# A change to a kernel

A Trainium2 kernel in raw Bass. Each change is traced through the code before it is run; then its result is given, and at the end why.

## The inputs

From the reference program:

~~~python
kernel_name = 'mk_flamingo_gated_d1_seqx_r8_d92ec9'
~~~

The reference program's inputs, by name, type and shape:

~~~text
x: float32 [4, 256, 512]
ctx_4096: float32 [4, 1601, 512]
g_xattn: float32 [1]
g_ffn: float32 [1]
L0_xattn_Wq: float32 [512, 4096]
L0_xattn_bq: float32 [4096]
L0_xattn_Wkv: float32 [512, 2048]
L0_xattn_bkv: float32 [2048]
L0_xattn_Wo: float32 [4096, 512]
L0_xattn_bo: float32 [512]
L0_ffn_W_base: float32 [512, 512]
L0_ffn_b_base: float32 [512]
L0_ffn_W_router: float32 [8, 512]
L0_ffn_A_stack: float32 [8, 16, 512]
L0_ffn_B_stack: float32 [8, 512, 16]
~~~

## The kernel

This version passes the check below. Parts that the changes do not touch are left out, as marked.

~~~python
import concourse.bass as bass
from concourse import mybir
from contextlib import ExitStack
F32 = mybir.dt.float32
F32R = mybir.dt.float32r
U32 = mybir.dt.uint32
ALU = mybir.AluOpType
ACT = mybir.ActivationFunctionType
AX = mybir.AxisListType
BATCH, TOK, DM = 4, 256, 512
HEADS, KVH, HD = 32, 8, 128
GQ = HEADS // KVH
KEYS = 1601
P = 128
SCALE = float(HD) ** -0.5
EPS = 1e-5
EXPERTS, RANK = 8, 16
LORA_SCALE = 32.0 / RANK
NT = BATCH * TOK // P
DC = DM // P
KT = -(-KEYS // P)
TAIL = KEYS - (KT - 1) * P
KEYS_E = KEYS + KEYS % 2
CW = 402
CHUNKS = [(c * CW, min(CW, KEYS_E - c * CW), min(CW, KEYS - c * CW)) for c in range(4)]
BANK = 512
DMA_SCRATCH = 16640
NSTEP = KVH * BATCH * 2
PG = 8
def keys_in(kt):
    return P if kt < KT - 1 else TAIL
def step_units():
    count = dict(O=0, T=0, P=0, S=0)
    units = []
    for kind in "STSSTSTPOTPTPSSSTTPSPTPOTSSSTSPTPPTSPSTSSTPPP":
        i = count[kind]
        count[kind] += 1
        units.append(("S", i // 4, i % 4) if kind == "S" else (kind, i))
    return units
def act_units():
    units = []
    count = dict(T=0, E=0, F=0)
    for kind in "TTTETTFTTTETFTETFTTTEFN":
        units.append((kind, count.get(kind, 0)))
        if kind in count:
            count[kind] += 1
    return units
def dve_units():
    units = []
    count = dict(A=0, T=0, M=0)
    for kind in "TMMTMMTTTMAITMMTMTTMMMMTTTMMMMTANL":
        units.append((kind, count.get(kind, 0)))
        if kind in count:
            count[kind] += 1
    return units
def build(nc, x, ctxt, g_xattn, g_ffn, Wq, bq, Wkv, bkv, Wo, bo, W_base, b_base, W_router,
          A_stack, B_stack, out):
    es = ExitStack()
    q_dram = nc.dram_tensor("q_scratch", (HEADS, P, BATCH * TOK), F32, kind="Internal").ap()
    k_dram = nc.dram_tensor("k_scratch", (BATCH * KVH, P, KEYS), F32, kind="Internal").ap()
    v_dram = nc.dram_tensor("v_scratch", (BATCH * KVH, P, KT * HD), F32, kind="Internal").ap()
    top = [DMA_SCRATCH]
    def sb(name, shape, dt=F32, at=None):
        size = 4
        for s in shape[1:]:
            size *= s
        at = top[0] if at is None else at
        at = -(-at // 32) * 32
        top[0] = at + size
        return nc.alloc_sbuf_tensor_at(name, list(shape), dt, offset=at)
    def sem(name):
        return es.enter_context(nc.semaphore(name))
    ident = sb("ident", [P, P])
# ... lines 74 to 77 left out
    stats = sb("stats", [P, NT, 6])
    mv = sb("mv", [P, NT, 2])
    veps = sb("veps", [P, NT])
    rstd = sb("rstd", [P, NT])
    WbT = sb("WbT", [P, DC, DM])
    RAT = sb("RAT", [P, DC, EXPERTS + EXPERTS * RANK])
    BT = sb("BT", [EXPERTS * RANK, DM])
# ... lines 85 to 88 left out
    z_ctx = top[0]
# ... lines 90 to 133 left out
    qh = [[sb(f"q_hi{i}", [P, 2 * TOK], F32R, at=max(top[0], z_end) if i == 0 else None),
           sb(f"q_lo{i}", [P, 2 * TOK], F32R)] for i in range(2)]
    acc = sb("acc", [P, NT, DM])
    bo_bc = sb("bo_bc", [P, DM], at=z_ctx)
    bb_bc = sb("bb_bc", [P, DM])
    gates = sb("gates", [P, 2])
    tg = sb("tanh_gates", [P, 2])
    iota_e = sb("iota_e", [P, EXPERTS])
    xr = sb("x_res", [P, NT, DM])
    f_y = [sb(f"f_y{i}", [P, DM]) for i in range(2)]
    f_x1 = [sb(f"f_x1_{i}", [P, DM]) for i in range(4)]
    z_f = top[0]
    f_xn = [sb(f"f_xn{i}", [P, DM], at=z_f if i == 0 else None) for i in range(2)]
    f_xT = [sb(f"f_xT{i}", [P, DC, P]) for i in range(2)]
    f_o = [sb(f"f_o{i}", [P, DM]) for i in range(2)]
    f_hc = [sb(f"f_hc{i}", [P, P]) for i in range(2)]
    f_hT = [sb(f"f_hT{i}", [P, P]) for i in range(2)]
    f_sm = [sb(f"f_small{i}", [P, 96]) for i in range(2)]
    f_ix = [sb(f"f_index{i}", [P, 8], U32) for i in range(2)]
    assert top[0] <= z_stage
    psum = es.enter_context(nc.psum_tensor("psum", [P, 8 * BANK], F32))
    def bank(i, w=BANK):
        return psum[:, i * BANK:i * BANK + w]
# ... lines 157 to 191 left out
    v_ev = sem("v_evacuated")
    v_st = [sem(f"v_stored{i}") for i in range(2)]
    pad = sem("pad_cleared")
    acc_0 = sem("acc_cleared")
    split_go = sem("split_may_start")
    k_ld = sem("k_loaded")
    v_ld = sem("v_loaded")
# ... lines 199 to 214 left out
    t_mm = sem("prob_transposed")
# ... lines 216 to 225 left out
    o_add = sem("o_accumulated")
    fx_ld = sem("ffn_inputs_loaded")
    g_rdy = sem("gates_ready")
    fv = sem("ffn_vector_steps")
    f_var = sem("ffn_var_ready")
    f_rstd = sem("ffn_rstd_ready")
    f_xn_s = sem("ffn_xn_ready")
    f_tr = sem("ffn_xT_transposed")
    f_xT_s = sem("ffn_xT_ready")
    f_ra = sem("ffn_router_and_a_ready")
    f_nm = sem("ffn_router_neg_max")
    f_ex = sem("ffn_router_exp")
    f_hc_s = sem("ffn_expert_hidden_ready")
    f_ht = sem("ffn_hidden_transposed")
    f_hT_s = sem("ffn_hT_ready")
    f_out = sem("ffn_product_ready")
    f_fin = sem("ffn_tile_ready")
    f_st = [sem(f"out_stored{i}") for i in range(2)]
    def need(eng, s, value):
        if isinstance(value, int) and value <= 0:
            return
        eng.wait_ge(s, value)
    def product(o, a, b, first, last):
        nc.tensor.matmul(o, a[1], b[0], start=first, stop=False)
        nc.tensor.matmul(o, a[0], b[1], start=False, stop=False)
        return nc.tensor.matmul(o, a[0], b[0], start=False, stop=last)
    def f32(ap):
        return ap.bitcast(F32)
    WQ_V = Wq.rearrange("(k p) n -> p k n", p=P)
    WKV_V = Wkv.rearrange("(k p) n -> k p n", p=P)
    X_V = x.rearrange("b (t p) n -> p (b t) n", p=P)
    OUT_V = out.rearrange("b (t p) n -> (b t) p n", p=P)
    VB = v_dram.rearrange("(b g) p (t d) -> b p t g d", b=BATCH, d=HD)
    Q_B = q_dram.rearrange("h d (b t) -> h d b t", b=BATCH)
    PE_UNITS, ACT_UNITS, DVE_UNITS = step_units(), act_units(), dve_units()
    FFN_GROUPS = DC + 3
    def ffn_group(n):
        if n < DC:
            return ([ffn_raw[:, n, k * P:(k + 1) * P] for k in range(DC)], P, P,
                    WbT[:, :, n * P:(n + 1) * P])
        if n == DC:
            return ([A_raw[:, k * P:(k + 1) * P] for k in range(DC)], P, P,
                    RAT[:, :, EXPERTS:EXPERTS + P])
        if n == DC + 1:
            return ([R_raw[:, k * P:(k + 1) * P] for k in range(DC)], P, EXPERTS, RAT[:, :, 0:EXPERTS])
        return ([B_raw[:, c, :] for c in range(DC)], P, P, BT[:, :].rearrange("p (c n) -> p c n", c=DC))
    block = es.enter_context(nc.Block())
    @block.sync
    def _(sp):
        for i in range(2):
            sp.dma_start(xn[:, 4 * i:4 * i + 4, :], X_V[:, 4 * i:4 * i + 4, :]).then_inc(x_ld[i], 16)
        def load_wq(g, hh):
            sp.dma_start(wq_raw[hh][:, :, :], WQ_V[:, :, bass.ds(g * GQ * HD + hh * HD, HD)])\
              .then_inc(wq_ld[hh], 16)
        for hh in range(GQ):
            load_wq(0, hh)
        def q_round(g, last):
            for hh in range(GQ):
                if not last:
                    sp.wait_ge(wq_split, GQ * g + hh + 1)
                    load_wq(g + 1, hh)
                sp.wait_ge(q_ev, 2 * (GQ * g + hh) + 2)
                sp.dma_start(q_dram[bass.ds(GQ * g + hh, 1), :, :].rearrange("a p n -> (a p) n"),
                             q_stage[hh % 2][:, :]).then_inc(q_st[hh % 2], 16)
        def load_ctx(b):
            sp.dma_start(ctx_raw[:, 0:KT - 1, :],
                         ctxt[bass.ds(b, 1), 0:(KT - 1) * P, :].rearrange("a (t p) n -> p (a t) n", p=P))\
              .then_inc(ctx_ld, 16)
            sp.dma_start(ctx_raw[0:TAIL, KT - 1, :],
                         ctxt[bass.ds(b, 1), (KT - 1) * P:KEYS, :].rearrange("a p n -> (a p) n"))\
              .then_inc(ctx_tail_ld, 16)
# ... lines 297 to 302 left out
        def store_v(b, kt):
            n = keys_in(kt)
            sp.wait_ge(v_ev, 2 * (KT * b + kt + 1))
            sp.dma_start(VB[bass.ds(b, 1), 0:n, kt, :, :].rearrange("a p g d -> p (a g) d"),
                         v_stage[kt % 2][0:n, :].rearrange("p (g d) -> p g d", d=HD))\
              .then_inc(v_st[kt % 2], 16)
        def kv_round(b, first, last):
            if not first:
                for kt in range(KT):
                    store_v(b - 1, kt)
            if not last:
                sp.wait_ge(c_t, KT * (b + 1))
                load_ctx(b + 1)
            for h in range(KVH):
                sp.wait_ge(k_ev, 4 * (KVH * b + h + 1))
                sp.dma_start(k_dram[bass.ds(b * KVH + h, 1), :, :].rearrange("a p n -> (a p) n"),
                             k_stage[h % 2][:, :]).then_inc(k_st[h % 2], 16)
# ... lines 320 to 326 left out
        def load_k(i, g, b):
            need(sp, k_split, i)
            sp.dma_start(k_raw[:, :], k_dram[bass.ds(b * KVH + g, 1), :, :].rearrange("a p n -> (a p) n"))\
              .then_inc(k_ld, 16)
        def load_v(i, g, b):
            need(sp, v_split, i)
            src = v_dram[bass.ds(b * KVH + g, 1), :, :].rearrange("a p n -> (a p) n")
            sp.dma_start(v_raw[:, 0:KT - 1, :], src[:, 0:(KT - 1) * HD].rearrange("p (t d) -> p t d", d=HD))\
              .then_inc(v_ld, 16)
            sp.dma_start(v_raw[0:TAIL, KT - 1, :], src[0:TAIL, (KT - 1) * HD:KT * HD]).then_inc(vt_ld, 16)
        def load_q(n, g, b, j):
            need(sp, q_split, n - 1)
            sp.dma_start(q_raw[j][:, :, :],
                         Q_B[bass.ds(GQ * g + 2 * j, 2), :, b, :].rearrange("h d t -> d h t"))\
              .then_inc(q_ld[j], 16)
        def load_wo(g):
            need(sp, wo_split, g)
            sp.dma_start(wo_raw[:, :, :], Wo[bass.ds(g * GQ * HD, GQ * HD), :]
                         .rearrange("(h d) n -> d h n", d=HD)).then_inc(wo_ld, 16)
        def a_loads(g, first):
            for b in range(BATCH):
                i = BATCH * g + b
                load_k(i, g, b)
                load_q(2 * i, g, b, 0)
                if b == 1:
                    load_wo(g)
                load_q(2 * i + 1, g, b, 1)
                if first and b == 0:
                    for kt in range(KT):
                        store_v(BATCH - 1, kt)
                    sp.wait_ge(v_st[0], 16 * BATCH * ((KT + 1) // 2))
                    sp.wait_ge(v_st[1], 16 * BATCH * (KT // 2))
                load_v(i, g, b)
        a_loads(0, True)
        with sp.Fori(1, KVH) as g:
            a_loads(g, False)
        sp.wait_ge(t_mm, (KT + 1) * NSTEP)
        sp.dma_start(xr[:, :, :], X_V).then_inc(fx_ld, 16)
        sp.dma_start(bo_bc[:, :], bo.partition_broadcast(P)).then_inc(fx_ld, 16)
        sp.dma_start(bb_bc[:, :], b_base.partition_broadcast(P)).then_inc(fx_ld, 16)
        sp.dma_start(gates[:, 0:1], g_xattn.partition_broadcast(P)).then_inc(fx_ld, 16)
        sp.dma_start(gates[:, 1:2], g_ffn.partition_broadcast(P)).then_inc(fx_ld, 16)
        for t in range(NT):
            sp.wait_ge(f_fin, t + 1)
            sp.dma_start(OUT_V[t], f_o[t % 2][:, :]).then_inc(f_st[t % 2], 16)
        for i in range(2):
            sp.wait_ge(f_st[i], 16 * NT // 2)
    @block.gpsimd
    def _(pool):
        pool.memset(ident[:, :], 0.0).then_inc(id_rdy, 1)
        pool.memset(half_neg[:, :], -0.5).then_inc(cst, 1)
        pool.wait_ge(id_rdy, 1)
# ... lines 379 to 381 left out
        for i in range(2):
            pool.wait_ge(x_var, i + 1)
            sl = slice(4 * i, 4 * i + 4)
            pool.tensor_tensor(rstd[:, sl], veps[:, sl], half_neg[:, sl], ALU.pow).then_inc(x_rstd, 1)
        def split(raw, hi, lo, hi_s, n, split_s):
            pool.sem_inc(split_go, 1)
            pool.tensor_scalar(hi, raw, 1.0, 0.0, ALU.mult, ALU.add).then_inc(hi_s, 1)
            pool.wait_ge(hi_s, n + 1)
            pool.tensor_tensor(lo, raw, f32(hi), ALU.subtract).then_inc(split_s, 1)
        def q_round(g, first):
            for hh in range(GQ):
                h = GQ * g + hh
                pool.wait_ge(wq_ld[hh], 16 * (g + 1))
                if not first:
                    pool.wait_ge(q_mm, 2 * (h - GQ + 1))
                split(wq_raw[hh][:, :, :], wq[hh][0][:, :, :], wq[hh][1][:, :, :], wq_hi_s, h, wq_split)
# ... lines 398 to 401 left out
        for i in range(2):
            for part in kh[i]:
                pool.memset(f32(part[:, KEYS:KEYS_E]), 0.0).then_inc(pad, 1)
        pool.memset(acc[:, :, :], 0.0).then_inc(acc_0, 1)
        def a_splits(g, first):
            for b in range(BATCH):
                i = BATCH * g + b
                pool.wait_ge(k_ld, 16 * (i + 1))
                if not first or i >= 2:
                    pool.wait_ge(s_mm, 24 * (i - 1))
                split(k_raw[:, :], kh[b % 2][0][:, 0:KEYS], kh[b % 2][1][:, 0:KEYS], k_hi_s, i, k_split)
                for j in range(2):
                    n = 2 * i + j
                    if b == 1 and j == 1:
                        pool.wait_ge(wo_ld, 16 * (g + 1))
                        if not first:
                            pool.wait_ge(o_mm, 2 * PG * g)
                        else:
                            pool.wait_ge(v_mm, 2 * KT * BATCH)
                        split(wo_raw[:, :, :], wo[0][:, :, :], wo[1][:, :, :], wo_hi_s, g, wo_split)
                    pool.wait_ge(q_ld[j], 16 * (i + 1))
                    if not first or n >= 2:
                        pool.wait_ge(s_mm, 12 * (n - 1))
                    split(q_raw[j][:, :, :].rearrange("p h t -> p (h t)"), qh[j][0][:, :],
                          qh[j][1][:, :], q_hi_s, n, q_split)
                pool.wait_ge(v_ld, 16 * (i + 1))
                pool.wait_ge(vt_ld, 16 * (i + 1))
                if first and b == 1:
                    pool.wait_ge(v_mm, 2 * KT * BATCH)
                if not first or i >= 2:
                    pool.wait_ge(pv_mm, KT * (2 * i - 2))
                hi, lo = vh[b % 2]
                full = slice(0, KT - 1)
                pool.sem_inc(split_go, 1)
                pool.tensor_scalar(hi[:, full, :], v_raw[:, full, :], 1.0, 0.0, ALU.mult, ALU.add)\
                    .then_inc(v_hi_s, 1)
                pool.tensor_scalar(hi[0:TAIL, KT - 1, :], v_raw[0:TAIL, KT - 1, :], 1.0, 0.0,
                                   ALU.mult, ALU.add).then_inc(v_hi_s, 1)
                pool.wait_ge(v_hi_s, 2 * i + 2)
                pool.tensor_tensor(lo[:, full, :], v_raw[:, full, :], f32(hi[:, full, :]), ALU.subtract)
                pool.tensor_tensor(lo[0:TAIL, KT - 1, :], v_raw[0:TAIL, KT - 1, :],
                                   f32(hi[0:TAIL, KT - 1, :]), ALU.subtract).then_inc(v_split, 1)
        a_splits(0, True)
        with pool.Fori(1, KVH) as g:
            a_splits(g, False)
        pool.wait_ge(t_mm, (KT + 1) * NSTEP)
        pool.iota(iota_e[:, :], [[1, EXPERTS]], base=0, channel_multiplier=0,
                  allow_small_or_imprecise_dtypes=True).then_inc(g_rdy, 1)
        for t in range(NT):
            pool.wait_ge(f_var, t + 1)
            pool.tensor_tensor(rstd[:, t:t + 1], veps[:, t:t + 1], half_neg[:, t:t + 1], ALU.pow)\
                .then_inc(f_rstd, 1)
    @block.scalar
    def _(act):
        act.dma_start(bias_rows[0:HEADS, :], bq.rearrange("(h d) -> h d", d=HD)).then_inc(bias_ld, 16)
        act.dma_start(bias_rows[HEADS:HEADS + KVH, :], bkv[0:KVH * HD].rearrange("(h d) -> h d", d=HD))\
# ... lines 458 to 461 left out
        for c in range(DC):
            act.dma_start(B_raw[:, c, :].rearrange("p (e r) -> p e r", r=RANK),
                          B_stack[:, c * P:(c + 1) * P, :].rearrange("e p r -> p e r")).then_inc(ffn_ld, 16)
        act.dma_start(bv_bc[:, :], bkv[KVH * HD:2 * KVH * HD].partition_broadcast(P)).then_inc(bv_ld, 16)
        act.wait_ge(b_mm, 1)
        act.activation(bqT[:, :], bank(4, HEADS), ACT.Copy, scale=SCALE).then_inc(b_rdy, 1)
        act.activation(bkT[:, :], bank(4)[:, HEADS:HEADS + KVH], ACT.Copy).then_inc(b_rdy, 1)
        for t in range(NT):
            act.wait_ge(xT_mm, t + 1)
# ... lines 471 to 486 left out
        def ctx_hi(b, kt):
            n = keys_in(kt)
            act.wait_ge(c_t, KT * b + kt + 1)
            act.activation(ctxT[0][:, :, kt * P:kt * P + n],
                           bank(6 + kt % 2).rearrange("p (k t) -> p k t", k=DC)[:, :, 0:n], ACT.Copy)\
               .then_inc(c_hi, 1)
        def kv_round(b, first):
            for kt in range(KT):
                ctx_hi(b, kt)
            for h in range(KVH):
                if not first or h >= 2:
                    act.wait_ge(k_st[h % 2], 16 * (4 * b + h // 2))
                for c, (at, _, valid) in enumerate(CHUNKS):
                    act.wait_ge(k_mm, 4 * (KVH * b + h) + c + 1)
                    act.activation(k_stage[h % 2][:, at:at + valid], bank(c, valid), ACT.Identity,
                                   bias=bkT[:, h:h + 1]).then_inc(k_ev, 1)
# ... lines 503 to 508 left out
        def a_step(n, s, has_s, has_m):
            m = n - 1
            par = s % 2
            for kind, i in ACT_UNITS:
                if kind == "T" and has_m:
                    act.wait_ge(t_mm, (KT + 1) * m + i + 1)
                    if i < KT:
                        rows_n = keys_in(i)
                        need(act, pv_mm, KT * m + (i - 2 if i else 0))
                        act.activation(pT[i % 3][0][0:rows_n, :], bank(4 + i % 2)[0:rows_n, :], ACT.Copy)\
                           .then_inc(pt_hi, 1)
                    else:
                        need(act, o_nrm, m)
                        act.activation(r_bc[:, :], bank(4 + i % 2), ACT.Copy).then_inc(r_cp, 1)
                elif kind == "E" and has_s:
                    if i == 0 and (not isinstance(n, int) or n >= 2):
                        act.wait_ge(t_mm, (KT + 1) * (n - 1))
                        act.wait_ge(rs_s, n - 1)
                    act.wait_ge(nm_s, 4 * n + i + 1)
                    act.activation(prob[par][i][:, 0:3 * CW].rearrange("p (c n) -> p c n", c=3),
                                   psum[:, 0:3 * BANK].rearrange("p (c n) -> p c n", c=3)[:, :, 0:CW],
                                   ACT.Exp, bias=nmax[:, i % 2, :], accum_out=rows[:, par, i, 0:1])\
                       .then_inc(ex_a, 1)
                elif kind == "F" and has_s:
                    act.activation(prob[par][i][:, 3 * CW:KEYS], bank(3, KEYS - 3 * CW), ACT.Exp,
                                   bias=nmax[:, i % 2, :], accum_out=rows[:, par, i, 1:2])\
                       .then_inc(ex_b, 1)
                elif kind == "N" and has_m:
                    act.wait_ge(o_nrm, m + 1)
                    need(act, o_mm, 2 * m)
                    act.activation(oT[0][:, :], o_f[:, :], ACT.Copy).then_inc(o_hi_s, 1)
        for s in range(PG):
            a_step(s, s, True, s > 0)
        with act.Fori(1, KVH) as g:
            for s in range(PG):
                a_step(PG * g + s, s, True, True)
        a_step(NSTEP, 0, False, True)
        act.wait_ge(fx_ld, 80)
        act.activation(tg[:, :], gates[:, :], ACT.Tanh).then_inc(g_rdy, 1)
        for t in range(NT + 2):
            if t < NT:
                p = t % 2
                act.wait_ge(f_tr, t + 1)
                act.activation(f_xT[p][:, :, :].rearrange("p k t -> p (k t)"), bank(5 + p), ACT.Copy)\
                   .then_inc(f_xT_s, 1)
            if 1 <= t <= NT:
                u = t - 1
                p = u % 2
                act.wait_ge(f_nm, u + 1)
                act.activation(f_sm[p][:, 8:16], bank(p, EXPERTS), ACT.Exp, bias=f_sm[p][:, 0:1],
                               accum_out=f_sm[p][:, 1:2]).then_inc(f_ex, 1)
                act.wait_ge(f_ht, u + 1)
                act.activation(f_hT[p][:, :], bank(7, P), ACT.Copy).then_inc(f_hT_s, 1)
    @block.vector
    def _(dve):
        for i in range(2):
            dve.wait_ge(x_ld[i], 16)
            for t in range(4 * i, 4 * i + 4):
                dve.bn_stats(stats[:, t, :], xn[:, t, :]).then_inc(x_stat, 1)
            for t in range(4 * i, 4 * i + 4):
                dve.wait_ge(x_stat, 5 * i + 4 * i + 4 if i else 4)
                dve.bn_aggr(mv[:, t, :], stats[:, t, :]).then_inc(x_stat, 1)
            dve.wait_ge(x_stat, 9 * i + 8)
            dve.tensor_scalar(veps[:, 4 * i:4 * i + 4], mv[:, 4 * i:4 * i + 4, 1], EPS, None, ALU.add)\
# ... lines 573 to 576 left out
        def xt_lo(t):
            dve.wait_ge(xT_hi_s, t + 1)
            sl = slice(t * P, (t + 1) * P)
            dve.tensor_tensor(xT[1][:, :, sl], bank(6 + t % 2).rearrange("p (k t) -> p k t", k=DC),
                              f32(xT[0][:, :, sl]), ALU.subtract).then_inc(xT_lo_s, 1)
        for t in range(NT):
            dve.wait_ge(x_rstd, t // 4 + 1)
# ... lines 584 to 615 left out
        def ctx_lo(b, kt):
            n = keys_in(kt)
            sl = slice(kt * P, kt * P + n)
            dve.wait_ge(c_hi, KT * b + kt + 1)
            dve.tensor_tensor(ctxT[1][:, :, sl],
                              bank(6 + kt % 2).rearrange("p (k t) -> p k t", k=DC)[:, :, 0:n],
                              f32(ctxT[0][:, :, sl]), ALU.subtract).then_inc(c_lo, 1)
        def v_evac(b, kt, first):
            n = keys_in(kt)
            if not first or kt >= 2:
                dve.wait_ge(v_st[kt % 2], 16 * ((KT + 1 - kt % 2) // 2 * b + kt // 2))
            for half in range(2):
                sl = slice(half * BANK, (half + 1) * BANK)
                dve.wait_ge(v_mm, 2 * (KT * b + kt) + half + 1)
                dve.tensor_tensor(v_stage[kt % 2][0:n, sl], bank(4 + half)[0:n, :], bv_bc[0:n, sl],
                                  ALU.add).then_inc(v_ev, 1)
# ... lines 632 to 642 left out
        def a_step(n, s, has_s, has_m, has_o):
            m = n - 1
            par = s % 2
            for kind, i in DVE_UNITS:
                if kind == "A" and has_o:
                    mo = n - 2
                    t = 2 * (((s - 2) % PG) // 2) + i
                    dve.wait_ge(o_mm, 2 * mo + i + 1)
                    need(dve, o_add, 2 * (mo - 1) + i + 1)
                    dve.tensor_tensor(acc[:, t, :], bank(7), acc[:, t, :], ALU.add)\
                       .then_inc(o_add, 1)
                elif kind == "I" and has_m:
                    dve.wait_ge(ex_b, 4 * (m + 1))
                    dve.tensor_tensor(rsum[:, :], rows[:, 1 - par, :, 0], rows[:, 1 - par, :, 1],
                                      ALU.add).then_inc(rs_s, 1)
                    dve.wait_ge(rs_s, m + 1)
                    need(dve, t_mm, (KT + 1) * m)
                    dve.reciprocal(rinv[:, :], rsum[:, :]).then_inc(ri_s, 1)
                elif kind == "T" and has_m:
                    rows_n = keys_in(i)
                    dve.wait_ge(pt_hi, KT * m + i + 1)
                    dve.tensor_tensor(pT[i % 3][1][0:rows_n, :], bank(4 + i % 2)[0:rows_n, :],
                                      f32(pT[i % 3][0][0:rows_n, :]), ALU.subtract).then_inc(pt_lo, 1)
                elif kind == "N" and has_m:
                    dve.wait_ge(pv_mm, KT * (m + 1))
                    dve.wait_ge(r_cp, m + 1)
                    need(dve, o_split, m)
                    dve.tensor_tensor(o_f[:, :], bank(6), r_bc[:, :], ALU.mult).then_inc(o_nrm, 1)
                elif kind == "L" and has_m:
                    dve.wait_ge(o_hi_s, m + 1)
                    dve.tensor_tensor(oT[1][:, :], o_f[:, :], f32(oT[0][:, :]), ALU.subtract)\
                       .then_inc(o_split, 1)
                elif kind == "M" and has_s:
                    qt, part = i // 4, i % 4
                    q = 4 * n + qt
                    if part == 0:
                        need(dve, nm_s, q - 1)
                        dve.wait_ge(s_mm, 3 * q + 1)
                        dve.tensor_reduce(mx[:, qt % 2, 0:1],
                                          psum[:, 0:2 * BANK].rearrange("p (c n) -> p c n", c=2)[:, :, 0:CW],
                                          AX.XY, ALU.max).then_inc(mx_s, 1)
                    elif part < 3:
                        c = part + 1
                        dve.wait_ge(s_mm, 3 * q + c)
                        dve.tensor_reduce(mx[:, qt % 2, part:part + 1], bank(c, CHUNKS[c][2]), AX.X,
                                          ALU.max).then_inc(mx_s, 1)
                    else:
                        dve.wait_ge(mx_s, 3 * q + 3)
                        need(dve, ex_b, q - 1)
                        dve.tensor_reduce(nmax[:, qt % 2, :], mx[:, qt % 2, :], AX.X, ALU.max,
                                          negate=True).then_inc(nm_s, 1)
        dve.wait_ge(acc_0, 1)
        for s in range(PG):
            a_step(s, s, True, s > 0, s > 1)
        with dve.Fori(1, KVH) as g:
            for s in range(PG):
                a_step(PG * g + s, s, True, True, True)
        a_step(NSTEP, 0, False, True, True)
        a_step(NSTEP + 1, 1, False, False, True)
        count = [0]
        def step(ins):
            count[0] += 1
            ins.then_inc(fv, 1)
            dve.wait_ge(fv, count[0])
        dve.wait_ge(o_add, 2 * NSTEP)
        dve.wait_ge(fx_ld, 80)
        dve.wait_ge(g_rdy, 2)
        for t in range(NT + 2):
            if t < NT:
                p = t % 2
                x1 = f_x1[t % 4]
                step(dve.tensor_tensor(f_y[p][:, :], acc[:, t, :], bo_bc[:, :], ALU.add))
                step(dve.scalar_tensor_tensor(x1[:, :], f_y[p][:, :], tg[:, 0:1], xr[:, t, :],
                                              ALU.mult, ALU.add))
                step(dve.bn_stats(stats[:, t, :], x1[:, :]))
                step(dve.bn_aggr(mv[:, t, :], stats[:, t, :]))
                dve.tensor_scalar(veps[:, t:t + 1], mv[:, t, 1:2], EPS, None, ALU.add).then_inc(f_var, 1)
                dve.wait_ge(f_rstd, t + 1)
                need(dve, f_tr, t - 1)
                dve.tensor_scalar(f_xn[p][:, :], x1[:, :], mv[:, t, 0:1], rstd[:, t:t + 1],
                                  ALU.subtract, ALU.mult).then_inc(f_xn_s, 1)
            if 1 <= t <= NT:
                u = t - 1
                p = u % 2
                sm = f_sm[p]
                pa = bank(p, EXPERTS + P)
                dve.wait_ge(f_ra, u + 1)
                dve.tensor_reduce(sm[:, 0:1], pa[:, 0:EXPERTS], AX.X, ALU.max, negate=True).then_inc(f_nm, 1)
                dve.wait_ge(f_ex, u + 1)
                step(dve.reciprocal(sm[:, 2:3], sm[:, 1:2]))
                step(dve.tensor_scalar(sm[:, 16:24], sm[:, 8:16], sm[:, 2:3], None, ALU.mult))
                step(dve.max(sm[:, 24:32], sm[:, 16:24]))
                step(dve.max_index(f_ix[p][:, :], sm[:, 24:32], sm[:, 16:24]))
                step(dve.tensor_copy(sm[:, 32:34], f_ix[p][:, 0:2]))
                step(dve.tensor_tensor(sm[:, 3:4], sm[:, 24:25], sm[:, 25:26], ALU.add))
                step(dve.reciprocal(sm[:, 4:5], sm[:, 3:4]))
                step(dve.tensor_scalar(sm[:, 34:36], sm[:, 24:26], sm[:, 4:5], LORA_SCALE,
                                       ALU.mult, ALU.mult))
                step(dve.tensor_scalar(sm[:, 40:48], iota_e[:, :], sm[:, 32:33], sm[:, 34:35],
                                       ALU.is_equal, ALU.mult))
                step(dve.tensor_scalar(sm[:, 48:56], iota_e[:, :], sm[:, 33:34], sm[:, 35:36],
                                       ALU.is_equal, ALU.mult))
                step(dve.tensor_tensor(sm[:, 56:64], sm[:, 40:48], sm[:, 48:56], ALU.add))
                need(dve, f_ht, u - 1)
                dve.tensor_tensor(f_hc[p][:, :].rearrange("p (e r) -> p e r", r=RANK),
                                  pa[:, EXPERTS:EXPERTS + P].rearrange("p (e r) -> p e r", r=RANK),
                                  sm[:, 56:64].unsqueeze(2).to_broadcast([P, EXPERTS, RANK]),
                                  ALU.mult).then_inc(f_hc_s, 1)
            if t >= 2:
                u = t - 2
                p = u % 2
                dve.wait_ge(f_out, u + 1)
                step(dve.tensor_tensor(f_y[p][:, :], bank(2 + u % 3), bb_bc[:, :], ALU.add))
                if u >= 2:
                    dve.wait_ge(f_st[p], 16 * (u // 2))
                dve.scalar_tensor_tensor(f_o[p][:, :], f_y[p][:, :], tg[:, 1:2], f_x1[u % 4][:, :],
                                         ALU.mult, ALU.add).then_inc(f_fin, 1)
                dve.wait_ge(f_fin, u + 1)
    @block.tensor
    def _(pe):
        pe.wait_ge(id_rdy, 2)
        pe.wait_ge(bias_ld, 32)
        nb = HEADS + KVH
        nc.tensor.transpose(bank(4, nb), bias_rows[:, :], ident[0:nb, 0:nb]).then_inc(b_mm, 1)
        for t in range(NT):
            pe.wait_ge(xn_rdy, t + 1)
            need(pe, xT_lo_s, t - 1)
            for k in range(DC):
                last = nc.tensor.transpose(bank(6 + t % 2)[:, k * P:(k + 1) * P],
                                           xn[:, t, k * P:(k + 1) * P], ident[:, :])
            last.then_inc(xT_mm, 1)
        pe.wait_ge(xT_lo_s, NT)
        def ffn_transposes(n):
            if n == 0:
                pe.wait_ge(ffn_ld, 16 * (3 + DC))
                pe.wait_ge(b_rdy, 2)
            need(pe, f_ev, n - 1)
            sources, ro, co, _ = ffn_group(n)
            for k, src in enumerate(sources):
                last = nc.tensor.transpose(bank(4 + n % 2)[0:ro, k * P:k * P + co], src,
                                           ident[0:co, 0:co])
            last.then_inc(f_mm, 1)
# ... lines 785 to 826 left out
        def k_chunk(b, h, c, first):
            at, w_, _ = CHUNKS[c]
            if not first:
                pe.wait_ge(k_ev, 4 * (KVH * b + h) + c - 3)
            for k in range(DC):
                last = product(bank(c, w_), [w[:, k, h * HD:(h + 1) * HD] for w in wk],
                               [a[:, k, at:at + w_] for a in ctxT], k == 0, k == DC - 1)
            last.then_inc(k_mm, 1)
        def k_heads(b):
            pe.wait_ge(c_lo, KT * (b + 1))
            for h in range(KVH):
                for c in range(len(CHUNKS)):
                    k_chunk(b, h, c, False)
        done = 0
        for c, (at, w_, valid) in enumerate(CHUNKS):
# ... lines 842 to 865 left out
        def a_step(g, n, s, has_s, has_m, has_o):
            m = n - 1
            i_m = ((s - 1) % PG) // 2
            for unit in PE_UNITS:
# ... lines 870 to 911 left out
                elif unit[0] == "S" and has_s:
# ... lines 913 to 927 left out
                    if c >= 1:
                        last.then_inc(s_mm, 1)
        pe.wait_ge(pad, 6)
        pe.wait_ge(v_ev, 2 * KT * BATCH)
# ... lines 932 to 934 left out
            for s in range(PG):
                a_step(g, PG * g + s, s, True, True, True)
        a_step(KVH, NSTEP, 0, False, True, True)
        a_step(KVH, NSTEP + 1, 1, False, False, True)
        for t in range(NT + 1):
            if t < NT:
                p = t % 2
                pe.wait_ge(f_xn_s, t + 1)
                need(pe, f_xT_s, t - 1)
                if t == 0:
                    pe.wait_ge(o_add, 2 * NSTEP)
                for k in range(DC):
                    last = nc.tensor.transpose(bank(5 + p)[:, k * P:(k + 1) * P],
                                               f_xn[p][:, k * P:(k + 1) * P], ident[:, :])
                last.then_inc(f_tr, 1)
                pe.wait_ge(f_xT_s, t + 1)
                need(pe, f_hc_s, t - 1)
                for k in range(DC):
                    last = nc.tensor.matmul(bank(p, EXPERTS + P), f_xT[p][:, k, :], RAT[:, k, :],
                                            start=k == 0, stop=k == DC - 1)
                last.then_inc(f_ra, 1)
                if t >= 3:
                    pe.wait_ge(f_fin, t - 2)
                for k in range(DC):
                    nc.tensor.matmul(bank(2 + t % 3), f_xT[p][:, k, :], WbT[:, k, :],
                                     start=k == 0, stop=False)
            if t >= 1:
                u = t - 1
                p = u % 2
                pe.wait_ge(f_hc_s, u + 1)
                need(pe, f_hT_s, u)
                nc.tensor.transpose(bank(7, P), f_hc[p][:, :], ident[:, :]).then_inc(f_ht, 1)
                pe.wait_ge(f_hT_s, u + 1)
                nc.tensor.matmul(bank(2 + u % 3), f_hT[p][:, :], BT[:, :], start=False, stop=True)\
                    .then_inc(f_out, 1)
    es.close()
_INS = ["x", "ctx_4096", "g_xattn", "g_ffn", "L0_xattn_Wq", "L0_xattn_bq", "L0_xattn_Wkv",
        "L0_xattn_bkv", "L0_xattn_Wo", "L0_xattn_bo", "L0_ffn_W_base", "L0_ffn_b_base",
        "L0_ffn_W_router", "L0_ffn_A_stack", "L0_ffn_B_stack"]
_OUT = ((4, 256, 512), "float32")
def kernel(**inputs):
# ... lines 976 to 981 left out
    for name in _INS:
        a = _np.ascontiguousarray(inputs[name])
        arrays[f"in_{name}"] = a
        args.append(nc.dram_tensor(f"in_{name}", a.shape, _mybir.dt.from_np(a.dtype), kind="ExternalInput").ap())
    shape, dtype = _OUT
    args.append(nc.dram_tensor("out", shape, _mybir.dt.from_np(_np.dtype(dtype)), kind="ExternalOutput").ap())
# ... lines 988 to 991 left out
~~~

## The check

Each version is built for the chip and then run in the instruction-level simulator with its race detector on. The run must end, and the outputs must be finite and agree with the reference within bounds. A version can fail by a data race, a semaphore race, a deadlock, NaN or inf, wrong values, a read of memory that it has not written, or a refusal by the build. The simulator fills memory that was never written with NaN and refuses most reads of bytes that still belong to an earlier tile. The race detector takes semaphore waits and drains, with what follows from them, as order. Queue order serves between TensorE's matmuls and transposes, except in the row-tile case below; on another engine it does not order a compute instruction's write after an earlier compute instruction's read, whatever the distance. It also counts as data races, when nothing orders them, two engines on one PSUM bank and 32-partition quadrant, reads included; two matmuls from different row tiles of one tiling mode into one bank and quadrant; and two Pool instructions in which different Q7 cores both read or both write the same 16 partitions, the cores being counted from each operand's start partition. A wait on an engine's compute instruction covers its earlier compute instructions. Most reads of SBUF or PSUM bytes last written under another tensor's name are refused, padding included.

## Change 1, to the kernel above

~~~diff
--- before.py
+++ after.py
@@ -134,14 +134,15 @@
     qh = [[sb(f"q_hi{i}", [P, 2 * TOK], F32R, at=max(top[0], z_end) if i == 0 else None),
            sb(f"q_lo{i}", [P, 2 * TOK], F32R)] for i in range(2)]
     acc = sb("acc", [P, NT, DM])
-    bo_bc = sb("bo_bc", [P, DM], at=z_ctx)
-    bb_bc = sb("bb_bc", [P, DM])
+    bb_bc = sb("bb_bc", [P, DM], at=z_ctx)
     gates = sb("gates", [P, 2])
     tg = sb("tanh_gates", [P, 2])
     iota_e = sb("iota_e", [P, EXPERTS])
     xr = sb("x_res", [P, NT, DM])
-    f_y = [sb(f"f_y{i}", [P, DM]) for i in range(2)]
+    assert top[0] <= z_ctx + 4 * 4 * KEYS
+    tgbb = sb("tanh_gate_b_base", [P, DM])
     f_x1 = [sb(f"f_x1_{i}", [P, DM]) for i in range(4)]
+    f_x1b = [sb(f"f_x1_bias{i}", [P, DM]) for i in range(4)]
     z_f = top[0]
     f_xn = [sb(f"f_xn{i}", [P, DM], at=z_f if i == 0 else None) for i in range(2)]
     f_xT = [sb(f"f_xT{i}", [P, DC, P]) for i in range(2)]
@@ -192,7 +193,7 @@
     v_ev = sem("v_evacuated")
     v_st = [sem(f"v_stored{i}") for i in range(2)]
     pad = sem("pad_cleared")
-    acc_0 = sem("acc_cleared")
+    acc_0 = sem("acc_holds_bias")
     split_go = sem("split_may_start")
     k_ld = sem("k_loaded")
     v_ld = sem("v_loaded")
@@ -227,12 +228,17 @@
     fx_ld = sem("ffn_inputs_loaded")
     g_rdy = sem("gates_ready")
     fv = sem("ffn_vector_steps")
+    f_x1_s = sem("ffn_x1_ready")
+    f_x1b_s = sem("ffn_x1_bias_ready")
     f_var = sem("ffn_var_ready")
     f_rstd = sem("ffn_rstd_ready")
     f_xn_s = sem("ffn_xn_ready")
     f_tr = sem("ffn_xT_transposed")
     f_xT_s = sem("ffn_xT_ready")
     f_ra = sem("ffn_router_and_a_ready")
+    f_idx = sem("ffn_top_index_ready")
+    f_place = sem("ffn_top_place_ready")
+    f_top1 = sem("ffn_top_one_weight_ready")
     f_nm = sem("ffn_router_neg_max")
     f_ex = sem("ffn_router_exp")
     f_hc_s = sem("ffn_expert_hidden_ready")
@@ -357,15 +363,16 @@
                     sp.wait_ge(v_st[0], 16 * BATCH * ((KT + 1) // 2))
                     sp.wait_ge(v_st[1], 16 * BATCH * (KT // 2))
                 load_v(i, g, b)
+        for t in range(NT):
+            sp.dma_start(acc[:, t, :], bo.partition_broadcast(P)).then_inc(acc_0, 16)
         a_loads(0, True)
         with sp.Fori(1, KVH) as g:
             a_loads(g, False)
-        sp.wait_ge(t_mm, (KT + 1) * NSTEP)
-        sp.dma_start(xr[:, :, :], X_V).then_inc(fx_ld, 16)
-        sp.dma_start(bo_bc[:, :], bo.partition_broadcast(P)).then_inc(fx_ld, 16)
-        sp.dma_start(bb_bc[:, :], b_base.partition_broadcast(P)).then_inc(fx_ld, 16)
+        sp.wait_ge(t_mm, (KT + 1) * (NSTEP - 1))
         sp.dma_start(gates[:, 0:1], g_xattn.partition_broadcast(P)).then_inc(fx_ld, 16)
         sp.dma_start(gates[:, 1:2], g_ffn.partition_broadcast(P)).then_inc(fx_ld, 16)
+        sp.dma_start(xr[:, :, :], X_V).then_inc(fx_ld, 16)
+        sp.dma_start(bb_bc[:, :], b_base.partition_broadcast(P)).then_inc(fx_ld, 16)
         for t in range(NT):
             sp.wait_ge(f_fin, t + 1)
             sp.dma_start(OUT_V[t], f_o[t % 2][:, :]).then_inc(f_st[t % 2], 16)
@@ -402,7 +409,6 @@
         for i in range(2):
             for part in kh[i]:
                 pool.memset(f32(part[:, KEYS:KEYS_E]), 0.0).then_inc(pad, 1)
-        pool.memset(acc[:, :, :], 0.0).then_inc(acc_0, 1)
         def a_splits(g, first):
             for b in range(BATCH):
                 i = BATCH * g + b
@@ -444,13 +450,17 @@
         a_splits(0, True)
         with pool.Fori(1, KVH) as g:
             a_splits(g, False)
-        pool.wait_ge(t_mm, (KT + 1) * NSTEP)
+        pool.wait_ge(t_mm, (KT + 1) * (NSTEP - 1))
         pool.iota(iota_e[:, :], [[1, EXPERTS]], base=0, channel_multiplier=0,
                   allow_small_or_imprecise_dtypes=True).then_inc(g_rdy, 1)
         for t in range(NT):
             pool.wait_ge(f_var, t + 1)
             pool.tensor_tensor(rstd[:, t:t + 1], veps[:, t:t + 1], half_neg[:, t:t + 1], ALU.pow)\
                 .then_inc(f_rstd, 1)
+            pool.wait_ge(f_x1_s, t + 1)
+            need(pool, f_fin, t - 3)
+            pool.tensor_tensor(f_x1b[t % 4][:, :], f_x1[t % 4][:, :], tgbb[:, :], ALU.add)\
+                .then_inc(f_x1b_s, 1)
     @block.scalar
     def _(act):
         act.dma_start(bias_rows[0:HEADS, :], bq.rearrange("(h d) -> h d", d=HD)).then_inc(bias_ld, 16)
@@ -543,22 +553,25 @@
             for s in range(PG):
                 a_step(PG * g + s, s, True, True)
         a_step(NSTEP, 0, False, True)
-        act.wait_ge(fx_ld, 80)
+        act.wait_ge(fx_ld, 64)
         act.activation(tg[:, :], gates[:, :], ACT.Tanh).then_inc(g_rdy, 1)
-        for t in range(NT + 2):
-            if t < NT:
-                p = t % 2
-                act.wait_ge(f_tr, t + 1)
-                act.activation(f_xT[p][:, :, :].rearrange("p k t -> p (k t)"), bank(5 + p), ACT.Copy)\
-                   .then_inc(f_xT_s, 1)
-            if 1 <= t <= NT:
-                u = t - 1
-                p = u % 2
-                act.wait_ge(f_nm, u + 1)
-                act.activation(f_sm[p][:, 8:16], bank(p, EXPERTS), ACT.Exp, bias=f_sm[p][:, 0:1],
-                               accum_out=f_sm[p][:, 1:2]).then_inc(f_ex, 1)
-                act.wait_ge(f_ht, u + 1)
-                act.activation(f_hT[p][:, :], bank(7, P), ACT.Copy).then_inc(f_hT_s, 1)
+        def xT_copy(t):
+            p = t % 2
+            act.wait_ge(f_tr, t + 1)
+            act.activation(f_xT[p][:, :, :].rearrange("p k t -> p (k t)"), bank(5 + p), ACT.Copy)\
+               .then_inc(f_xT_s, 1)
+        xT_copy(0)
+        xT_copy(1)
+        for t in range(1, NT + 1):
+            u = t - 1
+            p = u % 2
+            act.wait_ge(f_nm, u + 1)
+            act.activation(f_sm[p][:, 8:16], bank(p, EXPERTS), ACT.Exp, bias=f_sm[p][:, 0:1],
+                           accum_out=f_sm[p][:, 1:2]).then_inc(f_ex, 1)
+            if t + 1 < NT:
+                xT_copy(t + 1)
+            act.wait_ge(f_ht, u + 1)
+            act.activation(f_hT[p][:, :], bank(7, P), ACT.Copy).then_inc(f_hT_s, 1)
     @block.vector
     def _(dve):
         for i in range(2):
@@ -691,73 +704,89 @@
                         need(dve, ex_b, q - 1)
                         dve.tensor_reduce(nmax[:, qt % 2, :], mx[:, qt % 2, :], AX.X, ALU.max,
                                           negate=True).then_inc(nm_s, 1)
-        dve.wait_ge(acc_0, 1)
+        dve.wait_ge(acc_0, 16 * NT)
         for s in range(PG):
             a_step(s, s, True, s > 0, s > 1)
         with dve.Fori(1, KVH) as g:
             for s in range(PG):
                 a_step(PG * g + s, s, True, True, True)
         a_step(NSTEP, 0, False, True, True)
-        a_step(NSTEP + 1, 1, False, False, True)
         count = [0]
         def step(ins):
             count[0] += 1
             ins.then_inc(fv, 1)
             dve.wait_ge(fv, count[0])
+        def norm_stats(t):
+            x1 = f_x1[t % 4]
+            need(dve, f_x1b_s, t - 3)
+            dve.scalar_tensor_tensor(x1[:, :], acc[:, t, :], tg[:, 0:1], xr[:, t, :],
+                                     ALU.mult, ALU.add).then_inc(f_x1_s, 1)
+            dve.wait_ge(f_x1_s, t + 1)
+            step(dve.bn_stats(stats[:, t, :], x1[:, :]))
+            step(dve.bn_aggr(mv[:, t, :], stats[:, t, :]))
+            dve.tensor_scalar(veps[:, t:t + 1], mv[:, t, 1:2], EPS, None, ALU.add).then_inc(f_var, 1)
+        def norm_apply(t):
+            dve.wait_ge(f_rstd, t + 1)
+            need(dve, f_tr, t - 1)
+            dve.tensor_scalar(f_xn[t % 2][:, :], f_x1[t % 4][:, :], mv[:, t, 0:1], rstd[:, t:t + 1],
+                              ALU.subtract, ALU.mult).then_inc(f_xn_s, 1)
+        def router_max(t):
+            dve.wait_ge(f_ra, t + 1)
+            dve.tensor_reduce(f_sm[t % 2][:, 0:1], bank(t % 2, EXPERTS), AX.X, ALU.max, negate=True)\
+               .then_inc(f_nm, 1)
+        def router(t):
+            p = t % 2
+            sm = f_sm[p]
+            dve.wait_ge(f_ex, t + 1)
+            step(dve.reciprocal(sm[:, 2:3], sm[:, 1:2]))
+            step(dve.tensor_scalar(sm[:, 16:24], sm[:, 8:16], sm[:, 2:3], None, ALU.mult))
+            step(dve.max(sm[:, 24:32], sm[:, 16:24]))
+            dve.max_index(f_ix[p][:, :], sm[:, 24:32], sm[:, 16:24]).then_inc(f_idx, 1)
+            step(dve.tensor_tensor(sm[:, 3:4], sm[:, 24:25], sm[:, 25:26], ALU.add))
+            dve.wait_ge(f_idx, t + 1)
+            dve.tensor_copy(sm[:, 32:34], f_ix[p][:, 0:2]).then_inc(f_place, 1)
+            step(dve.reciprocal(sm[:, 4:5], sm[:, 3:4]))
+            step(dve.tensor_scalar(sm[:, 34:36], sm[:, 24:26], sm[:, 4:5], LORA_SCALE,
+                                   ALU.mult, ALU.mult))
+            dve.wait_ge(f_place, t + 1)
+            dve.tensor_scalar(sm[:, 40:48], iota_e[:, :], sm[:, 32:33], sm[:, 34:35],
+                              ALU.is_equal, ALU.mult).then_inc(f_top1, 1)
+            step(dve.tensor_scalar(sm[:, 48:56], iota_e[:, :], sm[:, 33:34], sm[:, 35:36],
+                                   ALU.is_equal, ALU.mult))
+            dve.wait_ge(f_top1, t + 1)
+            step(dve.tensor_tensor(sm[:, 56:64], sm[:, 40:48], sm[:, 48:56], ALU.add))
+            need(dve, f_ht, t - 1)
+            dve.tensor_tensor(f_hc[p][:, :].rearrange("p (e r) -> p e r", r=RANK),
+                              bank(p, EXPERTS + P)[:, EXPERTS:].rearrange("p (e r) -> p e r", r=RANK),
+                              sm[:, 56:64].unsqueeze(2).to_broadcast([P, EXPERTS, RANK]),
+                              ALU.mult).then_inc(f_hc_s, 1)
+        def finish(t):
+            dve.wait_ge(f_out, t + 1)
+            dve.wait_ge(f_x1b_s, t + 1)
+            if t >= 2:
+                dve.wait_ge(f_st[t % 2], 16 * (t // 2))
+            dve.scalar_tensor_tensor(f_o[t % 2][:, :], bank(2 + t % 3), tg[:, 1:2], f_x1b[t % 4][:, :],
+                                     ALU.mult, ALU.add).then_inc(f_fin, 1)
+        dve.wait_ge(fx_ld, 64)
+        dve.wait_ge(g_rdy, 2)
+        norm_stats(0)
+        step(dve.tensor_scalar(tgbb[:, :], bb_bc[:, :], tg[:, 1:2], None, ALU.mult))
+        norm_apply(0)
+        norm_stats(1)
+        norm_apply(1)
+        a_step(NSTEP + 1, 1, False, False, True)
         dve.wait_ge(o_add, 2 * NSTEP)
-        dve.wait_ge(fx_ld, 80)
-        dve.wait_ge(g_rdy, 2)
-        for t in range(NT + 2):
-            if t < NT:
-                p = t % 2
-                x1 = f_x1[t % 4]
-                step(dve.tensor_tensor(f_y[p][:, :], acc[:, t, :], bo_bc[:, :], ALU.add))
-                step(dve.scalar_tensor_tensor(x1[:, :], f_y[p][:, :], tg[:, 0:1], xr[:, t, :],
-                                              ALU.mult, ALU.add))
-                step(dve.bn_stats(stats[:, t, :], x1[:, :]))
-                step(dve.bn_aggr(mv[:, t, :], stats[:, t, :]))
-                dve.tensor_scalar(veps[:, t:t + 1], mv[:, t, 1:2], EPS, None, ALU.add).then_inc(f_var, 1)
-                dve.wait_ge(f_rstd, t + 1)
-                need(dve, f_tr, t - 1)
-                dve.tensor_scalar(f_xn[p][:, :], x1[:, :], mv[:, t, 0:1], rstd[:, t:t + 1],
-                                  ALU.subtract, ALU.mult).then_inc(f_xn_s, 1)
-            if 1 <= t <= NT:
-                u = t - 1
-                p = u % 2
-                sm = f_sm[p]
-                pa = bank(p, EXPERTS + P)
-                dve.wait_ge(f_ra, u + 1)
-                dve.tensor_reduce(sm[:, 0:1], pa[:, 0:EXPERTS], AX.X, ALU.max, negate=True).then_inc(f_nm, 1)
-                dve.wait_ge(f_ex, u + 1)
-                step(dve.reciprocal(sm[:, 2:3], sm[:, 1:2]))
-                step(dve.tensor_scalar(sm[:, 16:24], sm[:, 8:16], sm[:, 2:3], None, ALU.mult))
-                step(dve.max(sm[:, 24:32], sm[:, 16:24]))
-                step(dve.max_index(f_ix[p][:, :], sm[:, 24:32], sm[:, 16:24]))
-                step(dve.tensor_copy(sm[:, 32:34], f_ix[p][:, 0:2]))
-                step(dve.tensor_tensor(sm[:, 3:4], sm[:, 24:25], sm[:, 25:26], ALU.add))
-                step(dve.reciprocal(sm[:, 4:5], sm[:, 3:4]))
-                step(dve.tensor_scalar(sm[:, 34:36], sm[:, 24:26], sm[:, 4:5], LORA_SCALE,
-                                       ALU.mult, ALU.mult))
-                step(dve.tensor_scalar(sm[:, 40:48], iota_e[:, :], sm[:, 32:33], sm[:, 34:35],
-                                       ALU.is_equal, ALU.mult))
-                step(dve.tensor_scalar(sm[:, 48:56], iota_e[:, :], sm[:, 33:34], sm[:, 35:36],
-                                       ALU.is_equal, ALU.mult))
-                step(dve.tensor_tensor(sm[:, 56:64], sm[:, 40:48], sm[:, 48:56], ALU.add))
-                need(dve, f_ht, u - 1)
-                dve.tensor_tensor(f_hc[p][:, :].rearrange("p (e r) -> p e r", r=RANK),
-                                  pa[:, EXPERTS:EXPERTS + P].rearrange("p (e r) -> p e r", r=RANK),
-                                  sm[:, 56:64].unsqueeze(2).to_broadcast([P, EXPERTS, RANK]),
-                                  ALU.mult).then_inc(f_hc_s, 1)
+        for t in range(1, NT + 2):
+            if t + 1 < NT:
+                norm_stats(t + 1)
+            if t <= NT:
+                router_max(t - 1)
+            if t + 1 < NT:
+                norm_apply(t + 1)
+            if t <= NT:
+                router(t - 1)
             if t >= 2:
-                u = t - 2
-                p = u % 2
-                dve.wait_ge(f_out, u + 1)
-                step(dve.tensor_tensor(f_y[p][:, :], bank(2 + u % 3), bb_bc[:, :], ALU.add))
-                if u >= 2:
-                    dve.wait_ge(f_st[p], 16 * (u // 2))
-                dve.scalar_tensor_tensor(f_o[p][:, :], f_y[p][:, :], tg[:, 1:2], f_x1[u % 4][:, :],
-                                         ALU.mult, ALU.add).then_inc(f_fin, 1)
-                dve.wait_ge(f_fin, u + 1)
+                finish(t - 2)
     @block.tensor
     def _(pe):
         pe.wait_ge(id_rdy, 2)
@@ -935,38 +964,55 @@
             for s in range(PG):
                 a_step(g, PG * g + s, s, True, True, True)
         a_step(KVH, NSTEP, 0, False, True, True)
+        def xn_transposes(t):
+            p = t % 2
+            pe.wait_ge(f_xn_s, t + 1)
+            need(pe, f_xT_s, t - 1)
+            for k in range(DC):
+                last = nc.tensor.transpose(bank(5 + p)[:, k * P:(k + 1) * P],
+                                           f_xn[p][:, k * P:(k + 1) * P], ident[:, :])
+            last.then_inc(f_tr, 1)
+        def router_and_a(t):
+            p = t % 2
+            pe.wait_ge(f_xT_s, t + 1)
+            need(pe, f_hc_s, t - 1)
+            for k in range(DC):
+                last = nc.tensor.matmul(bank(p, EXPERTS + P), f_xT[p][:, k, :], RAT[:, k, :],
+                                        start=k == 0, stop=k == DC - 1)
+            last.then_inc(f_ra, 1)
+        def base_layer(t, k):
+            if k == 0 and t >= 3:
+                pe.wait_ge(f_fin, t - 2)
+            nc.tensor.matmul(bank(2 + t % 3), f_xT[t % 2][:, k, :], WbT[:, k, :],
+                             start=k == 0, stop=False)
+        def hidden_transpose(t):
+            pe.wait_ge(f_hc_s, t + 1)
+            need(pe, f_hT_s, t)
+            nc.tensor.transpose(bank(7, P), f_hc[t % 2][:, :], ident[:, :]).then_inc(f_ht, 1)
+        def experts_out(t):
+            pe.wait_ge(f_hT_s, t + 1)
+            nc.tensor.matmul(bank(2 + t % 3), f_hT[t % 2][:, :], BT[:, :], start=False, stop=True)\
+                .then_inc(f_out, 1)
+        xn_transposes(0)
+        router_and_a(0)
+        xn_transposes(1)
+        for k in range(DC):
+            base_layer(0, k)
         a_step(KVH, NSTEP + 1, 1, False, False, True)
-        for t in range(NT + 1):
+        pe.wait_ge(o_add, 2 * NSTEP)
+        for t in range(1, NT + 1):
             if t < NT:
-                p = t % 2
-                pe.wait_ge(f_xn_s, t + 1)
-                need(pe, f_xT_s, t - 1)
-                if t == 0:
-                    pe.wait_ge(o_add, 2 * NSTEP)
-                for k in range(DC):
-                    last = nc.tensor.transpose(bank(5 + p)[:, k * P:(k + 1) * P],
-                                               f_xn[p][:, k * P:(k + 1) * P], ident[:, :])
-                last.then_inc(f_tr, 1)
-                pe.wait_ge(f_xT_s, t + 1)
-                need(pe, f_hc_s, t - 1)
-                for k in range(DC):
-                    last = nc.tensor.matmul(bank(p, EXPERTS + P), f_xT[p][:, k, :], RAT[:, k, :],
-                                            start=k == 0, stop=k == DC - 1)
-                last.then_inc(f_ra, 1)
-                if t >= 3:
-                    pe.wait_ge(f_fin, t - 2)
-                for k in range(DC):
-                    nc.tensor.matmul(bank(2 + t % 3), f_xT[p][:, k, :], WbT[:, k, :],
-                                     start=k == 0, stop=False)
-            if t >= 1:
-                u = t - 1
-                p = u % 2
-                pe.wait_ge(f_hc_s, u + 1)
-                need(pe, f_hT_s, u)
-                nc.tensor.transpose(bank(7, P), f_hc[p][:, :], ident[:, :]).then_inc(f_ht, 1)
-                pe.wait_ge(f_hT_s, u + 1)
-                nc.tensor.matmul(bank(2 + u % 3), f_hT[p][:, :], BT[:, :], start=False, stop=True)\
-                    .then_inc(f_out, 1)
+                router_and_a(t)
+            if t + 1 < NT:
+                xn_transposes(t + 1)
+            if t < NT:
+                base_layer(t, 0)
+                base_layer(t, 1)
+            hidden_transpose(t - 1)
+            if t < NT:
+                base_layer(t, 2)
+                base_layer(t, 3)
+            experts_out(t - 1)
     es.close()
 _INS = ["x", "ctx_4096", "g_xattn", "g_ffn", "L0_xattn_Wq", "L0_xattn_bq", "L0_xattn_Wkv",
         "L0_xattn_bkv", "L0_xattn_Wo", "L0_xattn_bo", "L0_ffn_W_base", "L0_ffn_b_base",
~~~

### Trace

1. Hunks in order.
   - SBUF: `bo_bc` and `f_y` go. `bb_bc` moves to `z_ctx`. `tgbb` and `f_x1b` (4 tiles) are new, with an assert on the end of `xr`.
   - Semaphores: `acc_0` now counts DMAs. `f_x1_s`, `f_x1b_s`, `f_idx`, `f_place`, `f_top1` are new.
   - sync: 8 DMAs of `bo` into `acc`. The final loads wait for `(KT + 1) * (NSTEP - 1)`, and there are 4 of them.
   - gpsimd: the memset of `acc` goes, the iota wait drops by one step, and a `f_x1b` add follows each `rstd`.
   - scalar: `fx_ld` 64, with `xT_copy` hoisted one tile ahead.
   - vector: the tail is split into functions. `norm_stats(0)`, `tgbb`, `norm_apply(0)`, `norm_stats(1)`, `norm_apply(1)` come before `a_step(NSTEP + 1, ...)`.
   - tensor: tile 0, and the transposes of tile 1, come before the last O products.

2. Space, relative to `z_ctx` and assuming that start is a multiple of 32: `bb_bc` 0..2048, `gates` 2048, `tg` 2080, `iota_e` 2112..2144, `xr` 2144..18528, `tgbb` ..20576, `f_x1` ..28768, `f_x1b` ..36960, `f_xn` ..41056, `f_xT` ..45152, `f_o` ..49248, `f_hc` ..50272, `f_hT` ..51296, `f_sm` 384 each ..51680, `f_ix` ..51744. The first assert allows 4*4*1601 = 25616 against 18528, so it holds. The second compares with `z_stage`, whose line is left out; growth is 4096 bytes. Nothing printed shows it failing.

3. Does `acc` arrive in time? Eight DMAs of 16 give 128, and DVE waits `16 * NT` = 128, the full total, so partial counts of mixed DMAs cannot pass it. `acc` lies past `qh`, which starts at or above `z_end`. Starting from `bo` instead of zero replaces the removed add of `bo_bc`.

4. Can `xr` overwrite live `prob`? KT = 13, so the wait is 14*63 = 882: the transposes of m = 0..62 are done. m = 62 used `prob[0]` and m = 63 uses `prob[1]`. The assert of 25616 bytes matches four tiles of KEYS floats, one parity, though the allocation of `prob` is left out. On the printed lines the early loads and the iota are ordered after the reads of parity 0.

5. `f_x1` reaches byte 28768, which would touch parity 1. DVE writes it after `a_step(NSTEP, ...)`, whose N unit waits `pv_mm >= 13*64` and `r_cp >= 64`; both follow the final prob transposes. That order is closed by `dve.wait_ge(r_cp, m + 1)`.

6. PSUM of the early tile: transposes use banks 5 and 6, the router bank 0, the base layer bank 2. PE waits `f_xn_s` 1 and 2. These come from DVE after its N read of bank 6, after `r_cp` (ACT's last read of bank 5) and after `ex_b >= 256` (ACT's last reads of banks 0 to 3). The late O products use bank 7. `hidden_transpose(0)` writes bank 7 only after `pe.wait_ge(o_add, 2 * NSTEP)`. No conflict.

7. Early `acc` reads: tiles 0 and 1. The remaining `a_step(NSTEP + 1, 1, ...)` has t = 2*((-1 % 8)//2) + i = 6, 7. Tiles 0 and 1 got their last additions at mo = 56 and 57, covered by later `o_add` waits. Values are complete.

8. New name `tgbb`. Writer: `step(dve.tensor_scalar(tgbb[:, :], bb_bc[:, :], tg[:, 1:2], None, ALU.mult))`, on DVE, placed after the whole of `norm_stats(0)`, incrementing only `fv`. Reader: `pool.tensor_tensor(f_x1b[t % 4][:, :], f_x1[t % 4][:, :], tgbb[:, :], ALU.add)`. Which Pool wait covers the write for t = 0?
   - `pool.wait_ge(f_var, 1)`: incremented by the `veps` op, which DVE issues before `tgbb`.
   - `pool.wait_ge(f_x1_s, 1)`: incremented by the first op of `norm_stats(0)`, earlier still.
   - `need(pool, f_fin, -3)`: returns without a wait.
   
   Pool has no wait on `fv`. DVE's own wait inside `step` holds back DVE only.

9. Could something else order that pair? `norm_apply(0)` makes DVE wait for `f_rstd`, the opposite direction. The fresh `f_x1_s` value of 2 follows the completed `tgbb`, but Pool waits for 2 only at t = 1. So trip t = 0 is unordered with the write in every run; trips t = 1..7 are covered. The Trainium architecture overview states that engines synchronise only through semaphores, so nothing implicit closes this.

10. What is met: after `veps` completes, DVE can start `tgbb` at once, while Pool still does its small `pow` before the add. The write is thus likely recorded before or around the read, an unordered pair. If the read came first, it would see bytes last written under another name. The first reading is likelier, and both come from the missing order.

11. Remaining rotation. `norm_stats(4)` needs `f_x1b_s` 1, Pool's read of `f_x1[0]`. Pool at t = 4 needs `f_fin` 1, DVE's read of `f_x1b[0]`. `base_layer(3, 0)` needs `f_fin` 1, the read of bank 2. At ACT, `xT_copy(2)` waits `f_tr` 3, whose transposes PE issues after `base_layer(0, *)`, so `f_xT[0]` is free.

12. Deadlock: `finish(0)` in DVE trip 2 needs `f_out` 1, given by PE trip 1. `norm_apply(3)` in DVE trip 2 needs `f_tr` 2, given before the loop. `router_and_a(2)` needs `f_hc_s` 1, given in DVE trip 1. Pool's t = 4 stall on `f_fin` comes after its `rstd`, so `norm_apply(4)` proceeds. The loops run through.

13. Router chain: `f_idx`, `f_place` and `f_top1` each count one per tile and are waited at t + 1 before the dependent read. The algebra tg1*(bank + bb) + x1 = tg1*bank + (x1 + tg1*bb) holds. `finish` has one PSUM tensor input, and Pool's add has only SBUF operands; both legal.

14. Weighing: the one open access is Pool's t = 0 read of `tgbb` against DVE's write, unordered on every schedule. The forecast is a data race report there; a refused stale read is the less likely alternative.

Verdict before the run: it fails with a data race (chance of passing: 4 in 100).

### Result

The version failed with a data race.

~~~text
RaceCondition: Single-core race (core 0)
READ(tanh_gate_b_base_143) without proper synchronization with prior op WRITE(tanh_gate_b_base_143) which is DVE instruction #2507, but this READ is only synchronized with DVE instructions through #2506.
Prior Instruction I-5971 : DVE TensorScalarPtr out=[dt.float32@tanh_gate_b_base_143_set:[[512, 128], [1, 512]]] in=[dt.float32@bb_bc_138_set:[[512, 128], [1, 512]], dt.float32@tanh_gates_140_set+1:[[2, 128], [1, 1]]] op0=AluOpType.mult reverse0=False op1=AluOpType.bypass reverse1=False apply_transpose=False is_tensor_scalar_addr=False is_scalar_tensor_tensor=False is_tensor_tensor_scan=False negate_second_output=False  update:S[ffn_vector_steps]++1
Current Instruction I-1273 :  PL TensorTensor wait:S[ffn_x1_ready]>=1 out=[dt.float32@f_x1_bias0_148_set:[[512, 128], [1, 512]]] in=[dt.float32@f_x1_0_144_set:[[512, 128], [1, 512]], dt.float32@tanh_gate_b_base_143_set:[[512, 128], [1, 512]]] op=AluOpType.add  update:S[ffn_x1_bias_ready]++1
~~~

## Trying a fix

Steps 8 and 9 found it: DVE #2507 is the `tgbb` write, while Pool's tile-0 read waits `ffn_x1_ready` >= 1 and has DVE order only through #2506. Writing `tgbb` before `norm_stats(0)` puts it under that wait, with no new semaphore.

~~~diff
--- before.py
+++ after.py
@@ -770,6 +770,6 @@
         dve.wait_ge(fx_ld, 64)
         dve.wait_ge(g_rdy, 2)
+        step(dve.tensor_scalar(tgbb[:, :], bb_bc[:, :], tg[:, 1:2], None, ALU.mult))
         norm_stats(0)
-        step(dve.tensor_scalar(tgbb[:, :], bb_bc[:, :], tg[:, 1:2], None, ALU.mult))
         norm_apply(0)
         norm_stats(1)
~~~

`tgbb` now completes, through the wait in `step`, before the operation that raises `f_x1_s` to 1, so every Pool add is covered. Its inputs remain behind `fx_ld` 64 and `g_rdy` 2. Counts and addresses do not change, and no wait cycle arises. The remaining risk is a later fault that the first race hid, perhaps in an overlap that rests on left-out lines; the printed rotations hold. Chance of passing: 90 in 100.

The patched version passed the check.

The run confirms that the move closes the reported race and that no later fault stops the check; the patched version was not run on a chip. It cures the fault and keeps the Pool add. It gives up the overlap of the `tgbb` multiply with Pool's first `pow`, since `f_var` now follows that multiply. With the old DVE order, a `pool.wait_ge(fv, 3)` before Pool's first add would also order the pair; that form was not run.

## Why change 1 failed

The deciding rule is in the Trainium skill's architecture overview: engines run in parallel and synchronise only through semaphores. Before the change no Pool instruction used the bias: DVE alone read `bb_bc`, behind `dve.wait_ge(fx_ld, 80)`, and DVE alone wrote and read `f_y`, with the waits inside `step` between. A chip would be exposed too, since Pool can read `tgbb` before or during the write, and a bad `f_x1b[0]` goes into output tile 0. How often that would happen was not measured.

The trace in hindsight. Step 8 decided it, by setting Pool's waits at t = 0 against the semaphore that the `tgbb` write increments. Step 9 rightly found no other order for t = 0 and found the later trips covered.

Step 2 is false in "`f_sm` 384 each ..51680, `f_ix` ..51744": two tiles of 384 bytes from 51296 end at 52064, and two of 32 bytes then end at 52128. The growth of 4096 bytes stands.

Step 2 left the `z_stage` assert open; the result settles that it holds, since the build got through. Step 10's doubt between a race and a refused stale read is settled as a race. Step 4 rested on the left-out allocation of `prob`; the pass of the patched version shows no fault there, but the exact placement of `xr` over it stays a reading of the assert.

To carry over. When a precomputed operand is written on one engine and read on another, match the reader's first-trip waits to the semaphore of that very write or of anything ordered after it, such as a later compute instruction of the writer; a wait on an instruction issued before the write, or the writer's own wait on its own semaphore, does not cover it.
